# A change to a kernel

A Trainium2 kernel in raw Bass. Each change is traced through the code before it is run; then its result is given, and at the end why.

## The inputs

From the reference program:

~~~python
kernel_name = 'mk_conv_preact_d4_conv_nchw384_r2_9b6290'
~~~

The reference program's inputs, by name, type and shape:

~~~text
x: float32 [16, 192, 32, 32]
L0_conv_w_large: float32 [192, 1, 13, 13]
L0_conv_w_small: float32 [192, 1, 3, 3]
L0_conv_g_l: float32 [192]
L0_conv_b_l: float32 [192]
L0_conv_m_l: float32 [192]
L0_conv_v_l: float32 [192]
L0_conv_g_s: float32 [192]
L0_conv_b_s: float32 [192]
L0_conv_m_s: float32 [192]
L0_conv_v_s: float32 [192]
L0_conv_g_i: float32 [192]
L0_conv_b_i: float32 [192]
L0_conv_m_i: float32 [192]
L0_conv_v_i: float32 [192]
L1_conv_w_qkv: float32 [576, 192]
L1_conv_b_qkv: float32 [576]
L1_conv_w_proj: float32 [192, 192]
L1_conv_b_proj: float32 [192]
L1_conv_bias_table: float32 [49, 6]
L2_conv_W_proj: float32 [416, 192]
L2_conv_b_proj: float32 [416]
L2_conv_A_log: float32 [192, 16]
L2_conv_D: float32 [192]
L2_conv_dt_bias: float32 [192]
L2_conv_W_out: float32 [192, 192]
L2_conv_b_out: float32 [192]
L3_conv_W_proj: float32 [416, 192]
L3_conv_b_proj: float32 [416]
L3_conv_A_log: float32 [192, 16]
L3_conv_D: float32 [192]
L3_conv_dt_bias: float32 [192]
L3_conv_W_out: float32 [192, 192]
L3_conv_b_out: float32 [192]
~~~

## The kernel

This version passes the check below. Parts that the changes do not touch are left out, as marked.

~~~python
import numpy as np
from contextlib import ExitStack
import concourse.bass as bass
from concourse import mybir
F32 = mybir.dt.float32
BF16 = mybir.dt.bfloat16
ALU = mybir.AluOpType
ACT = mybir.ActivationFunctionType
AX = mybir.AxisListType
TAPS, STRIP, STRIPS, IMAGES = 13, 4, 8, 16
ROWS_PER_WINDOW, WINDOWS = 4, 4
J = 16
STEP, QUAD, QUADS = 12, 4, 3
# ... lines 14 to 20 left out
        self.first = isinstance(it, int) and it == 0 and s == 0
# ... lines 22 to 25 left out
def conv_layer(nc, tag, x_src, x_dst, w, consts):
    ctx = ExitStack()
    with ctx:
        sb = lambda name, shape, dt=F32: ctx.enter_context(nc.sbuf_tensor(f"{tag}_{name}", shape, dt))
        ps = lambda name, shape: ctx.enter_context(nc.psum_tensor(f"{tag}_{name}", shape, F32))
        sem = lambda name: ctx.enter_context(nc.semaphore(f"{tag}_{name}"))
        PIX = STRIP * 32
# ... lines 33 to 37 left out
        xn = sb("xn", [128, 2, STEP, PIX])
# ... lines 39 to 43 left out
        ident = sb("ident", [128, 128])
# ... lines 45 to 55 left out
        room1 = xn[:].rearrange("p a c x -> p (a c x)")
# ... lines 57 to 65 left out
        consts_loaded, weights_step, power_made = sem("consts_loaded"), sem("weights_step"), sem("power_made")
# ... lines 67 to 78 left out
        N_CONSTS = 13
# ... lines 80 to 96 left out
        with nc.Block() as block:
            @block.sync
            def _(sp):
                for r in range(ROWS_PER_WINDOW):
                    sp.dma_start(w_large[TAPS * r:TAPS * (r + 1), :].rearrange("p (j c) -> p j c", j=J),
                                 w["large"][3 - r:3 - r + J].rearrange("j x c -> x j c")).then_inc(consts_loaded, 16)
                    sp.dma_start(w_small[TAPS * r:TAPS * (r + 1), :].rearrange("p (j c) -> p j c", j=6),
                                 w["small"][8 - r:8 - r + 6].rearrange("j x c -> x j c")).then_inc(consts_loaded, 16)
                sp.dma_start(variances[:, :], w["variances"]).then_inc(variances_loaded, 16)
                for t, a in ((scales[:, 0:9 * 192], w["scales"]), (centre, consts["centre"]), (toeplitz_rule, consts["toeplitz_rule"]),
                             (ident[:], consts["ident"]), (strip_avg[:], consts["strip_avg"])):
                    sp.dma_start(t, a).then_inc(consts_loaded, 16)
# ... lines 109 to 133 left out
            def _(pe):
# ... lines 135 to 138 left out
                def transposes(k, q):
                    half, quad = (k.s, q) if q < QUADS else (1 - k.s, 0)
                    slot = (QUADS * k.s + q) % 2
# ... lines 142 to 145 left out
                    for i in range(QUAD):
                        last = nc.tensor.transpose(tr_ps[:, slot, PIX * i:PIX * (i + 1)],
                                                   xn[:, half, QUAD * quad + i, :], ident[:, :])
                    last.then_inc(transposed, 1)
                def build(k, fills):
                    for i in fills:
# ... lines 152 to 159 left out
                        for xi in range(X_PER_FILL):
                            for part, t in enumerate((w_hi_mid, w_low)):
# ... lines 162 to 165 left out
                def convolve(k, q):
                    slot = (QUADS * k.s + q) % 2
# ... lines 168 to 172 left out
                    for i in range(QUAD):
                        for o in range(WINDOWS):
                            first = 4 * (WINDOWS - 1 - o)
                            last = nc.tensor.matmul(out_ps[:, slot, PIX * i:PIX * (i + 1)],
                                                    strips_t[slot][:, i, IMAGES * o:IMAGES * o + 128],
# ... lines 178 to 192 left out
                pe.wait_ge(consts_loaded, 16 * N_CONSTS)
# ... lines 194 to 217 left out
            def _(dve):
# ... lines 219 to 246 left out
                def normalise(pair, half, cs):
                    for g in range(2):
                        gg = 2 * half + g
                        last = nc.vector.tensor_scalar(
                            xn[:, half, GROUP_CH * g:GROUP_CH * (g + 1), :].rearrange("p c x -> p (c x)"),
# ... lines 252 to 254 left out
                def strips(k, q):
                    slot = (QUADS * k.s + q) % 2
# ... lines 257 to 259 left out
                    t = tr_ps[:, slot, :].rearrange("p (c m) -> p c m", c=QUAD)
                    nc.vector.tensor_copy(strips_t[slot][0:64, :, 2 * IMAGES:2 * IMAGES + 128], t[64:128, :, :])
                    nc.vector.tensor_copy(strips_t[slot][64:128, :, IMAGES:IMAGES + 128], t[0:64, :, :]).then_inc(strips_made, 1)
                def add(k, q):
                    slot = (QUADS * k.s + q) % 2
# ... lines 265 to 268 left out
                    nc.vector.tensor_tensor(view, out_ps[:, slot, :].rearrange("p (c x y) -> p c y x", c=QUAD, y=STRIP),
# ... lines 270 to 290 left out
                def prepare():
# ... lines 292 to 300 left out
                    dve.wait_ge(consts_loaded, 16 * N_CONSTS)
# ... lines 302 to 365 left out
        self.first = isinstance(it, int) and it == 0 and s == 0
    def count(self, per_batch, more):
        return self.it * (2 * per_batch) + (self.s * per_batch + more)
CHUNK = 96
# ... lines 370 to 372 left out
TILES_S = 2 * S_STEPS
OWN = ["x.2", "dx.1", "dx.2"]
TURN = 9
def fill_order(first, last):
    slots = {
        1: ["x.2"], 2: ["dx.1"], 3: ["norm"], 5: ["tail.0"], 6: ["dx.2"], 8: ["tail.1"], 9: ["tail.2"], 11: ["de.0"],
# ... lines 379 to 388 stand in the diff
    def __init__(self, it, per_pair, offset):
        self.number = it * per_pair + offset
        self.static_first = isinstance(self.number, int) and self.number == 0
class Pass(Batch):
    def __init__(self, it, s, layer):
        super().__init__(it, s)
        self.layer = layer
def ssm_layers(nc, x_src, x_dst, w2, w3, consts, images):
    tag, ws, its = "ssm", (w2, w3), images // 2
# ... lines 398 to 400 left out
    with ctx:
        sb = lambda name, shape, dt=F32: ctx.enter_context(nc.sbuf_tensor(f"{tag}_{name}", shape, dt))
        ps = lambda name, shape: ctx.enter_context(nc.psum_tensor(f"{tag}_{name}", shape, F32))
        sem = lambda name: ctx.enter_context(nc.semaphore(f"{tag}_{name}"))
        C, L, HALF = CHUNK, 1024, 512
        x = sb("x", [C, 2, L])
        x_res = sb("x_res", [128, 3, HALF])
        o_sb = sb("o_sb", [128, 3, HALF])
        xn = sb("xn", [C + 1, 2, 2, HALF])
        delta = sb("delta", [128, 3, HALF])
        relu = sb("relu", [128, HALF])
        dx = sb("dx", [128, HALF])
# ... lines 413 to 423 left out
        w_delta = [sb(f"w_delta_{i}", [C + 1, 2, 192]) for i in range(2)]
        w_x = [sb(f"w_x_{i}", [C + 1, 2, 192]) for i in range(2)]
        w_bc = [sb(f"w_bc_{i}", [C + 1, 2, 64]) for i in range(2)]
        w_out = [sb(f"w_out_{i}", [128, 3, 3, 128]) for i in range(2)]
        d_skip = [sb(f"d_skip_{i}", [128, 3]) for i in range(2)]
        a_neg = sb("a_neg", [128, 2, 24])
        b_out = [sb(f"b_out_{i}", [128, 3]) for i in range(2)]
        ident = sb("ident", [128, 128])
        lane = sb("lane", [128, 64])
        state_sum = sb("state_sum", [128, 64])
        group_avg = sb("group_avg", [C, C])
        stats = sb("stats", [C, 4, 6])
        moments = sb("moments", [C, 2, 2])
        mean_sq = sb("mean_sq", [C, 2])
        g_neg_mean = sb("g_neg_mean", [C, 2])
        g_mean_sq = sb("g_mean_sq", [C, 2])
        g_sq_eps = sb("g_sq_eps", [C, 2])
        var_eps = sb("var_eps", [C, 2])
        rstd = sb("rstd", [C, 2])
        shift = sb("shift", [C, 2])
        minus_half = sb("minus_half", [C, 2])
        eps = sb("eps", [C, 1])
        u_ps = ps("u_ps", [128, U_RING, 2, HALF])
# ... lines 447 to 453 stand in the diff
        out_stored = sem("out_stored")
        c_stored = sem("c_stored")
        c_store_seen = sem("c_store_seen")
        c_loaded = [sem(f"c_loaded{q}") for q in range(4)]
        rep_loaded = [sem(f"rep_loaded{db}") for db in range(3)]
        filled = sem("filled")
# ... lines 460 to 487 left out
            return isinstance(n.it, int) and n.it == 2 * its - 1 and n.s == 1
        def before(n):
            return at(n.it, 0, n.layer) if n.s else at(n.it - 1, 1, n.layer)
        def after(n):
            return at(n.it, 1, n.layer) if n.s == 0 else at(n.it + 1, 0, n.layer)
        def slots(n):
# ... lines 494 to 501 stand in the diff
                    offset = len(FIRST_FILLS) - EARLY + n.s * per + len(flat(slots(n)))
                    return Fill(n.it, 2 * per, offset + int(name[5:]))
            else:
                host = n if name in OWN else before(n)
            offset = len(FIRST_FILLS) - (0 if host.first else EARLY) + host.s * per
            return Fill(host.it, 2 * per, offset + flat(slots(host)).index(name))
# ... lines 508 to 514 left out
        def schedule(eng, prologue, early, late, tail):
# ... lines 516 to 533 left out
            tail(at(2 * its - 1, 1))
        def image(t, n):
            return t[n.layer][n.count(1, -n.layer * images)]
        def of_half(t, g):
            return t.rearrange("p (a g k j) -> p g a k j", a=4, g=2, k=4, j=32)[:, g]
        def by_lane(t):
            return t.rearrange("p (k a j) -> p a k j", k=4, a=4, j=32)
        def in_order(t):
# ... lines 542 to 548 stand in the diff
                def load(n):
                    sp.dma_start(x[:, :, :], image(sources, n).rearrange("(c p) h w -> p c (h w)", p=C)).then_inc(x_loaded, 16)
                def load_residual(n):
                    for g in range(2):
                        for q in range(3):
                            sp.dma_start(x_res[64 * g:64 * g + 64, q, :].rearrange("p (a z) -> p a z", a=4),
                                         res_rows(image(sources, n), g)[:, q]).then_inc(res_loaded, 16)
# ... lines 556 to 561 left out
                def store_c(n):
                    await_drained(sp, fill(n, "bc"))
# ... lines 564 to 573 left out
                def load_delta(n, db):
                    sp.wait_ge(delta_made, n.count(3, db + 1))
                    if db == 2 and not n.first:
                        sp.sem_inc(delta_seen, 1)
                        sp.wait_ge(decay_made, n.count(TILES_S, 0))
                        sp.sem_inc(rep_free, 1)
                    for g in range(2):
                        for par in range(2):
                            sp.dma_start(delta_rep[64 * par:64 * par + 64, db, :].rearrange("p (a g z) -> p g a z", a=4, g=2)[:, g],
# ... lines 583 to 613 stand in the diff
                        store(before(n))
                    if not is_last(n) and not is_last(m):
                        sp.wait_ge(xn_made, m.count(1, 1))
                        load(after(m))
                    if not n.first:
                        sp.wait_ge(out_stored, n.count(96, 0))
                        load_residual(n)
                    if not is_last(n):
                        store_c(m)
                        load_delta(m, 0)
# ... lines 624 to 628 left out
                        load_delta(m, 1)
                        load_c(m, 1)
                def tail(n):
                    store(n)
                    sp.wait_ge(out_stored, n.count(96, 96))
                schedule(sp, prologue, early, late, tail)
            @block.tensor
            def _(pe):
                def fill_u(n, w):
                    s, win = divmod(w, 2)
                    db, npq = divmod(s, 4)
                    if npq == 0 and win == 0:
                        await_drained(pe, fill(n, f"dx.{db}"))
# ... lines 642 to 657 left out
                def sum_states(n, s):
# ... lines 659 to 662 left out
                    for npi in range(2):
                        for g in range(2):
                            last = nc.tensor.matmul(y_ps[64 * g:64 * g + 64, :], state_sum[:, :],
# ... lines 666 to 668 left out
                def norm(n):
                    pe.wait_ge(mean_squared, n.count(1, 1))
                    nc.tensor.matmul(scratch[0:C, 0:2], group_avg[:, :], moments[:, :, 0], start=True, stop=True)
                    nc.tensor.matmul(scratch[0:C, 2:4], group_avg[:, :], moments[:, :, 1], start=True, stop=False)
                    nc.tensor.matmul(scratch[0:C, 2:4], group_avg[:, :], mean_sq[:, :], start=False,
                                     stop=True).then_inc(filled, 1)
                def project(n, wt, db):
                    pe.wait_ge(xn_made, n.count(1, 1))
                    for ci in range(2):
                        for g in range(2):
                            last = nc.tensor.matmul(scratch[64 * g:64 * g + 64, :], wt[n.layer][:, ci, 64 * db:64 * db + 64],
                                                    xn[:, ci, g, :], start=(ci == 0), stop=(ci == 1))
                    last.then_inc(filled, 1)
                def project_bc(n):
                    pe.wait_ge(xn_made, n.count(1, 1))
                    for ci in range(2):
                        for i in range(4):
                            which, g = divmod(i, 2)
                            last = nc.tensor.matmul(scratch[32 * i:32 * i + 32, :], w_bc[n.layer][:, ci, 32 * which:32 * which + 32],
                                                    xn[:, ci, g, :], start=(ci == 0), stop=(ci == 1))
                    last.then_inc(filled, 1)
                def turn_b(n):
                    pe.wait_ge(bc_kept, n.count(1, 1))
                    pe.sem_inc(rows_seen, 1)
                    for k in range(4):
                        last = nc.tensor.transpose(scratch[:, 64 * k:64 * k + 64], b_rows[:, 128 * k:128 * k + 128], ident[0:64, 0:64])
                    last.then_inc(filled, 1)
                def turn_dx(n, db):
                    pe.wait_ge(dx_made, n.count(3, db + 1))
                    for k in range(4):
                        last = nc.tensor.transpose(scratch[:, 128 * k:128 * k + 128], dx[:, 128 * k:128 * k + 128],
                                                   ident[:, :])
                    last.then_inc(filled, 1)
# ... lines 702 to 707 stand in the diff
                    last.then_inc(filled, 1)
                def make(n, name):
                    kind, _, i = name.partition(".")
                    await_bank(fill(n, name))
                    if kind == "norm":
                        norm(n)
                    elif kind == "de":
                        project(n, w_delta, int(i))
                    elif kind == "x":
                        project(n, w_x, int(i))
                    elif kind == "bc":
                        project_bc(n)
                    elif kind == "bt":
                        turn_b(n)
                    elif kind == "dx":
                        turn_dx(n, int(i))
                    else:
# ... lines 725 to 731 stand in the diff
                    fill_u(n, 0)
                    fill_u(n, 1)
                def part(n, windows):
                    for w in windows:
                        if w == TURN:
                            make_slot(n, w)
                        if w + 2 < S_WINDOWS:
                            fill_u(n, w + 2)
                        elif not is_last(n):
                            fill_u(after(n), w + 2 - S_WINDOWS)
                        if w % 2 == 0:
                            if w >= 4:
                                sum_states(n, w // 2 - 2)
                            elif not n.first:
                                sum_states(before(n), w // 2 + S_STEPS - 2)
                        if w != TURN:
                            make_slot(n, w)
                def early(n):
                    part(n, range(TURN))
                def late(n):
                    part(n, range(TURN, S_WINDOWS))
                def tail(n):
                    sum_states(n, S_STEPS - 2)
# ... lines 755 to 761 stand in the diff
                def exps(n, s):
                    db, npq = divmod(s, 4)
                    if npq == 0:
                        act.wait_ge(rep_loaded[db], n.count(64, 64))
                    for npi in range(2):
                        if not (n.first and s < 2):
                            act.wait_ge(scanned, n.count(SCANS, 4 * (s - 2) + 3 + npi))
                        col = 8 * db + 2 * npq + npi
                        nc.scalar.activation(decay[:, 2 * (s % 2) + npi, :], delta_rep[:, db, :], ACT.Exp,
                                             scale=a_neg[:, n.layer, col:col + 1]).then_inc(decay_made, 1)
# ... lines 772 to 774 left out
                def take_norm(n):
                    f = fill(n, "norm")
                    k = n.count(3, 0)
                    await_fill(act, f)
                    nc.scalar.activation(g_neg_mean[:, :], scratch[0:C, 0:2], ACT.Copy, scale=-1.0).then_inc(norm_step, 1)
                    nc.scalar.activation(g_sq_eps[:, :], scratch[0:C, 2:4], ACT.Identity,
# ... lines 781 to 789 left out
                def normalise(n):
                    act.wait_ge(shift_made, n.count(1, 1))
                    for ci in range(2):
                        for g in range(2):
                            last = nc.scalar.activation(by_lane(xn[0:C, ci, g, :]), of_half(x[:, ci, :], g), ACT.Identity,
                                                        scale=rstd[:, ci:ci + 1], bias=shift[:, ci:ci + 1])
                    last.then_inc(xn_made, 1)
                def take_delta(n, db):
                    f = fill(n, f"de.{db}")
                    k = n.count(6, 2 * db)
                    await_fill(act, f)
                    nc.scalar.activation(in_order(delta[:, db, :]), by_lane(scratch[:, :]), ACT.Abs)
                    if not (n.first and db == 0):
                        act.wait_ge(delta_made, n.count(3, db))
                    nc.scalar.activation(in_order(relu[:, :]), by_lane(scratch[:, :]), ACT.Relu).then_inc(drained, 1)
                    await_drained(act, f)
                    nc.scalar.activation(delta[:, db, :], delta[:, db, :], ACT.Exp, scale=-1.0).then_inc(soft_step, 1)
                    act.wait_ge(soft_step, k + 1)
                    nc.scalar.activation(delta[:, db, :], delta[:, db, :], ACT.Ln, bias=1.0).then_inc(soft_step, 1)
                def take_bc(n):
                    f = fill(n, "bc")
# ... lines 811 to 814 left out
                def take_b(n):
                    f = fill(n, "bt")
                    await_fill(act, f)
                    nc.scalar.activation(b_t[:, :], scratch[:, 0:256], ACT.Copy).then_inc(drained, 1)
                def take_x(n, db):
                    f = fill(n, f"x.{db}")
                    await_fill(act, f)
                    nc.scalar.activation(in_order(y_sb[:, n.s, db, :]), by_lane(scratch[:, :]), ACT.Copy,
                                         scale=d_skip[n.layer][:, db:db + 1])
                    if not (n.first and db == 0):
                        act.wait_ge(dx_made, n.count(3, db))
                    nc.scalar.activation(x_kept[:, :], scratch[:, :], ACT.Copy).then_inc(drained, 1)
                def take_dx(n, db):
                    f = fill(n, f"dx.{db}")
                    await_fill(act, f)
                    nc.scalar.activation(dx_t[:, n.s, db, :, :].rearrange("p k m -> p (k m)"), scratch[:, :],
                                         ACT.Copy).then_inc(drained, 1)
                def take_output(n, q):
# ... lines 833 to 844 stand in the diff
                            take_delta(of, int(i))
                        elif kind == "bc":
                            take_bc(of)
                        elif kind == "bt":
                            take_b(of)
                        elif kind == "x":
                            take_x(of, int(i))
# ... lines 852 to 872 stand in the diff
                    if s < S_STEPS - 1:
                        exps(n, s + 1)
                    elif not last:
                        exps(after(n), 0)
                    if s == 1 and not last:
                        square_mean(after(n))
# ... lines 879 to 881 left out
                    if s == 3 and not last:
                        normalise(after(n))
                def early(n):
                    for s in range(TURN // 2 + 1):
                        step(n, s)
                def late(n):
                    for s in range(TURN // 2 + 1, S_STEPS):
                        step(n, s)
                def tail(n):
# ... lines 891 to 897 stand in the diff
                schedule(act, prologue, early, late, tail)
            @block.vector
            def _(dve):
                def scan(n, s, win, npi):
                    k = n.count(SCANS, 4 * s + npi)
                    if npi == 0:
# ... lines 904 to 927 left out
                def diagonals(n, npq):
                    if npq == 0:
                        await_drained(dve, fill(n, "bt"))
                    b = b_t[:, :].rearrange("p (c m) -> p c m", c=16)[:, :, 2 * npq:2 * npq + 2]
                    b = b[:, :, None, :].to_broadcast([128, 16, 32, 2])
                    m = lane[:, :].rearrange("p (j i) -> p j i", i=2)[:, None, :, :].to_broadcast([128, 16, 32, 2])
                    nc.vector.tensor_tensor(b_diag[:, npq].rearrange("p c a (j i) -> p (c a) j i", i=2), b, m,
                                            ALU.mult).then_inc(diag_made, 1)
                def keep_y(n, db):
                    dve.wait_ge(y_summed, n.count(S_STEPS, 4 * db + 4))
                    nc.vector.tensor_tensor(y_sb[:, n.s, db, :], y_ps[:, :], y_sb[:, n.s, db, :], ALU.add).then_inc(y_kept, 1)
                def prologue(n):
                    nc.vector.memset(minus_half[:, :], -0.5)
                    nc.vector.memset(eps[:, :], 1e-5).then_inc(consts_made, 1)
# ... lines 942 to 948 stand in the diff
                        diagonals(n, npq)
                def window(n, w):
                    last = is_last(n)
                    scan(n, w // 2, w % 2, 0)
                    if w in (17, 19, 21, 23) and not last:
                        diagonals(after(n), w // 2 - 8)
                    scan(n, w // 2, w % 2, 1)
                    if w == 3 and not n.first:
                        keep_y(before(n), 2)
                    if w in (11, 19):
                        keep_y(n, w // 8 - 1)
                    if not last:
                        if w < 2:
                            channel_stats(after(n), w)
                        if w == 2:
                            channel_moments(after(n))
# ... lines 965 to 970 left out
                def tail(n):
                    keep_y(n, 2)
                schedule(dve, prologue, early, late, tail)
            @block.gpsimd
            def _(pool):
# ... lines 976 to 987 left out
                def finish_delta(n, db):
                    pool.wait_ge(soft_step, n.count(6, 2 * db + 2))
                    nc.gpsimd.tensor_tensor(delta[:, db, :], relu[:, :], delta[:, db, :], ALU.add).then_inc(delta_made, 1)
                def make_dx(n, db):
                    pool.wait_ge(delta_made, n.count(3, db + 1))
                    await_drained(pool, fill(n, f"x.{db}"))
                    view = lambda t: t.rearrange("p (k a j) -> p k a j", k=4, a=4, j=32)
                    d = delta[:, db, :].rearrange("p (a k j) -> p k a j", a=4, k=4, j=32)
                    if db:
                        await_fill(pool, fill(n, f"dx.{db - 1}"))
                    elif not n.first:
                        await_fill(pool, fill(before(n), "dx.2"))
                    nc.gpsimd.tensor_tensor(view(dx[:, :]), view(x_kept[:, :]), d, ALU.mult).then_inc(dx_made, 1)
                def add_residual(n, q):
                    if q == 0:
                        pool.wait_ge(res_loaded, n.count(96, 96))
                    await_drained(pool, fill(n, f"tail.{q}"))
# ... lines 1005 to 1016 stand in the diff
                    if s == 1 and not last:
                        power(after(n))
                    if s in (2, 4, 5) and not n.first:
                        add_residual(before(n), (2, 4, 5).index(s))
                    if not last:
                        if s in (6, 8, 9):
                            finish_delta(after(n), (6, 8, 9).index(s))
                        if s in (7, 10):
                            make_dx(after(n), s // 10)
# ... lines 1026 to 1031 left out
                def tail(n):
# ... lines 1033 to 1035 left out
                schedule(pool, prologue, early, late, tail)
HEADS, HEAD = 6, 32
WIN, PAD, SIDE = 7, 3, 32
TILE_H, TILE_W = 8, 16
TILES = [(ty, tx) for ty in (0, 3, 1, 2) for tx in (0, 1)]
# ... lines 1041 to 1054 left out
    first = 512 * tx + 128 * ty
    return slice(first, first + 128)
def attention(nc, tag, x_src, x_dst, w, consts, batches):
    L, HALF = 1024, 512
    ctx = ExitStack()
    with ctx:
        sb = lambda name, shape, dt=F32: ctx.enter_context(nc.sbuf_tensor(f"{tag}_{name}", shape, dt))
        ps = lambda name, shape: ctx.enter_context(nc.psum_tensor(f"{tag}_{name}", shape, F32))
        sem = lambda name: ctx.enter_context(nc.semaphore(f"{tag}_{name}"))
        x = sb("x", [CHUNK, 2, L])
        x_res = sb("x_res", [CHUNK, 2, L])
        xn = sb("xn", [CHUNK, 2, L])
# ... lines 1067 to 1075 left out
        P_SLOTS = 3
# ... lines 1077 to 1087 left out
        group_avg = sb("group_avg", [CHUNK, CHUNK])
        ident = sb("ident", [128, 128])
        ones = sb("ones", [128, HEAD])
# ... lines 1091 to 1114 left out
        consts_loaded, consts_made = sem("consts_loaded"), sem("consts_made")
# ... lines 1116 to 1135 left out
        class Use:
            def __init__(self, n, offset):
                self.unit = (A_FILLS * n.s + offset) % 2
                self.number = n.it * (2 * A_FILLS) + (A_FILLS * n.s + offset)
                self.before = n.it * A_FILLS + (A_FILLS * n.s + offset) // 2
                self.none_before = isinstance(self.before, int) and self.before == 0
# ... lines 1142 to 1158 left out
        def await_unit(pe, f):
            if not f.none_before:
                pe.wait_ge(drained[f.unit], f.before)
# ... lines 1162 to 1167 left out
        def await_drained(eng, f):
            eng.wait_ge(drained[f.unit], f.before + 1)
        def after(n):
            return ZERO if n is None else (Batch(n.it, 1) if n.s == 0 else Batch(n.it + 1, 0))
        def before(n):
            return Batch(n.it, 0) if n.s else Batch(n.it - 1, 1)
        def schedule(eng, prologue, main, tail):
# ... lines 1175 to 1183 left out
            tail(Batch(last_pair + 1, 0))
# ... lines 1185 to 1190 left out
        N_CONSTS = 11
# ... lines 1192 to 1194 left out
        with nc.Block() as block:
            @block.sync
            def _(sp):
                sp.dma_start(x[:, :, :], src[0]).then_inc(x_loaded, 16)
                for t, a in ((w_qk, w["w_qk"]), (w_v, w["w_v"]), (w_o, w["w_o"]), (b_v, w["b_v"]),
                             (qk_bias, w["b_qk"]), (b_o, w["b_o"]), (qk_scale, consts["qk_scale"]),
                             (group_avg, consts["group_avg"]), (ident, consts["ident"]),
                             (floor, consts["floor"]), (ln_pad, consts["ln_pad"])):
                    sp.dma_start(t[:], a).then_inc(consts_loaded, 16)
                sp.dma_start(mask_room[0], consts["masks"][:, 0, :]).then_inc(masks_loaded, 16)
                sp.dma_start(mask_room[1], consts["masks"][:, 1, :]).then_inc(masks_loaded, 16)
                sp.dma_start(den_sel_room, consts["den_sel"]).then_inc(masks_loaded, 16)
# ... lines 1207 to 1210 left out
                def move_parts(n):
                    m = after(n)
                    q, k = 0, 1
                    for part, (t, made, k_made, places) in enumerate((
# ... lines 1215 to 1222 left out
                        if part == 0 and n is not None and not n.first:
                            sp.wait_ge(group_done, before(n).count(2, 2))
# ... lines 1225 to 1228 left out
                def move_rows(n):
                    m = after(n)
# ... lines 1231 to 1239 left out
                def store(n_next):
                    await_all(sp, [(drained[f.unit], f.before + 1) for f in (out_use(n_next, 0), out_use(n_next, 1))])
# ... lines 1242 to 1262 left out
            def _(pe):
                def norm(n):
# ... lines 1265 to 1267 left out
                    nc.tensor.matmul(work[0:CHUNK, f.unit, 0, 0:4], group_avg[:, :],
                                     moments[:, :, :].rearrange("p a b -> p (a b)"), start=True,
                                     stop=True).then_inc(filled, 1)
                def project(n):
                    m = after(n)
                    pe.wait_ge(xn_made, m.count(1, 1))
                    for j in range(3):
                        f = project_use(n, j)
                        await_unit(pe, f)
                        for half in range(2):
                            for c in range(2):
                                last = nc.tensor.matmul(work[:, f.unit, half, :], w_qk[:, c, 128 * j:128 * (j + 1)],
                                                        xn[:, c, half * HALF:(half + 1) * HALF],
                                                        start=(c == 0), stop=(c == 1))
                        last.then_inc(filled, 1)
                    for j in range(4):
                        f = project_use(n, 3 + j)
                        await_unit(pe, f)
                        for i in range(2):
                            for c in range(2):
                                last = nc.tensor.matmul(work[:, f.unit, i, 0:192], xn[:, c, tile_at(TILES[2 * j + i])], w_v[:, c, :],
                                                        start=(c == 0), stop=(c == 1))
                        last.then_inc(filled, 1)
                def scores(f, m, g, i, on_a, on_b, off_a, off_b, rows):
                    await_unit(pe, f)
                    for k, (ti, hh) in enumerate(units(i)):
                        tx = TILES[ti][1]
                        head = GROUP * g + hh
                        r0, r1, own, size, cols = halo(TILES[ti])
                        out = work[:, f.unit, k, :]
                        for part in range(2):
                            for on, off, r, first in ((on_a, off_a, 128, True), (on_b, off_b, rows, False)):
                                tokens = image(off[m.s][0:r, head, :])
                                last = nc.tensor.matmul(
                                    out[:, 0:own] if part == 0 else out[:, own:size], on[m.s][0:r, head, tile_at(TILES[ti])],
# ... lines 1303 to 1305 left out
                def pass_a(n):
                    m = after(n)
# ... lines 1308 to 1313 left out
                def values(n, g, i):
                    slot = i % P_SLOTS
                    pe.wait_ge(probs_made, n.count(24, UNIT_PAIRS * g + i + 1))
                    for part in range(2):
                        for k, (ti, hh) in enumerate(units(i)):
                            tx = TILES[ti][1]
                            r0, r1, own, size, cols = halo(TILES[ti])
                            head = GROUP * g + hh
                            p = probs[:, slot, k, 0:own] if part == 0 else \
                                probs[:, slot, k, own:size].rearrange("p (y x) -> p y x", x=PAD)
                            for to, rows, by in ((acc, quadrant(hh), v[n.s][:, ti, HEAD * head:HEAD * (head + 1)]),
                                                 (acc_den, quadrant(DEN_AT[hh]), ones[:, :])):
# ... lines 1326 to 1349 left out
                def v_made(n):
                    f = project_use(None if n.first else before(n), 6)
                    return drained[f.unit], f.before + 1
# ... lines 1353 to 1364 left out
                def to_row_layout(n):
                    f = rows_use(n)
                    await_unit(pe, f)
                    pe.wait_ge(max_step, after(n).count(5, 5))
                    for g in range(2):
                        last = nc.tensor.transpose(work[0:120, f.unit, g, 0:128],
                                                   to_rows[:, g, :, :].rearrange("p a b -> p (a b)"), ident[:, :])
                    last.then_inc(filled, 1)
                def prologue():
                    norm("start")
                    project(None)
                    pass_a(None)
                    norm(None)
                    to_row_layout(None)
                def main(n):
# ... lines 1380 to 1386 left out
                    if has(n, 2):
                        norm(n)
# ... lines 1389 to 1391 left out
                pe.wait_ge(consts_loaded, 16 * N_CONSTS)
# ... lines 1393 to 1395 left out
            def _(act):
                def normalise(m):
                    act.wait_ge(norm_step, m.count(7, 7))
                    if not m.first:
                        f = project_use(None if is_static(m, 1) else before(before(m)), 6)
                        await_fill(act, f)
                    for c in range(2):
                        last = nc.scalar.activation(image(xn[:, c, :]), x[:, c, :].rearrange("p (y s x) -> p s y x", s=2, x=TILE_W), ACT.Identity,
                                                    scale=rstd[:, c:c + 1], bias=shift[:, c:c + 1])
                    last.then_inc(xn_made, 1)
                def take_qk(n):
                    m = after(n)
# ... lines 1408 to 1419 left out
                def middle_part(n):
                    act.wait_ge(rest_made, after(n).count(3, 3))
# ... lines 1422 to 1443 left out
                def padding_terms(n):
                    act.wait_ge(max_step, after(n).count(5, 3))
                    nc.scalar.activation(pad_exp[:, :, :, :], pad_arg[:, :, :, :], ACT.Exp).then_inc(pad_made, 1)
                def take_rows(n):
                    f = rows_use(n)
                    await_fill(act, f)
                    if n is not None:
                        act.wait_ge(rows_stored, after(n).count(32, 0))
                    nc.scalar.activation(rows_bf[:, :, :], work[0:120, f.unit, :, 0:128], ACT.Copy).then_inc(rows_made, 1)
                    act.wait_ge(rows_made, after(n).count(1, 1))
# ... lines 1454 to 1477 left out
                act.wait_ge(consts_loaded, 16 * N_CONSTS)
# ... lines 1479 to 1481 left out
            def _(dve):
# ... lines 1483 to 1514 left out
                def take_v(n):
                    m = after(n)
                    if n is not None and not n.first:
                        dve.wait_ge(group_done, before(n).count(2, 2))
# ... lines 1519 to 1523 left out
                def copy_stacks(n, part):
                    m = after(n)
# ... lines 1526 to 1531 left out
                def maxima(n):
                    m = after(n)
# ... lines 1534 to 1550 left out
                    if n is not None:
                        await_fill(dve, rows_use(None if n.first else before(n)))
                    nc.vector.tensor_scalar(m_hi[:], m_max[:], -1.0, None, ALU.mult).then_inc(max_step, 1)
                    dve.wait_ge(max_step, m.count(5, 2))
                    nc.vector.scalar_tensor_tensor(flat(m_lo), flat(m_max), -1.0, flat(m_hi), ALU.mult, ALU.subtract)
# ... lines 1556 to 1564 left out
                def flat(t):
                    return t[:].rearrange("p a b c -> p (a b c)")
                def split_padding(n):
                    m = after(n)
# ... lines 1569 to 1599 left out
                def prologue():
                    norm_stats(ZERO)
                    dve.wait_ge(consts_loaded, 16 * N_CONSTS)
# ... lines 1603 to 1615 left out
                def main(n):
                    if not n.first:
                        divide(before(n), 1)
# ... lines 1619 to 1634 left out
                def tail(n_next):
                    divide(before(n_next), 1)
                    residual(n_next)
                nc.vector.memset(minus_half[:, :], -0.5)
                nc.vector.memset(ones[:, :], 1.0).then_inc(consts_made, 1)
                schedule(dve, prologue, main, tail)
            @block.gpsimd
            def _(pool):
                def split(n):
                    m = after(n)
# ... lines 1645 to 1666 left out
def shape_constants():
    p = np.arange(128)
    out = {}
    out["state_sum"] = (p[:, None] % 64 == np.arange(64)[None, :]).astype(np.float32)
    out["lane"] = np.repeat(p[:, None] % 32 == np.arange(32)[None, :], 2, 1).astype(np.float32)
    out["ones"] = np.ones((1, 2, 2, 512), np.float32)
    g = np.arange(96) // 6
    out["group_avg"] = ((g[:, None] == g[None, :]) / 6.0).astype(np.float32)
# ... lines 1675 to 1687 left out
    out["qk_scale"] = np.stack([np.full(128, 32 ** -0.5), np.ones(128), np.where(p < 64, 32 ** -0.5, 1.0)], 1).astype(np.float32)
    out["ident"] = np.eye(128, dtype=np.float32)
# ... lines 1690 to 1699 left out
    r, dx = np.divmod(np.arange(52), 13)
    centre = (dx[:, None] == 6) & (5 + np.arange(6)[None, :] == 6 + r[:, None])
    out["centre"] = np.repeat(centre.astype(np.float32), 192, 1)
    rule = np.zeros((116, 4, 63), np.float32)
    for base in (0, 64):
        rule[base:base + 52] = (r[:, None, None] == np.arange(4)[None, :, None]) & (dx[:, None, None] == np.arange(63)[None, None] - 25)
# ... lines 1706 to 1718 left out
def ssm_weights(W_proj, b_proj, A_log, D, dt_bias, W_out, b_out):
# ... lines 1720 to 1724 left out
    of = np.concatenate([384 + b_order.reshape(-1), 400 + np.arange(16)])
    w_bc, b_bc = np.zeros((64, 192), np.float32), np.zeros(64, np.float32)
    w_bc[at], b_bc[at] = W_proj[of], b_proj[of]
# ... lines 1728 to 1731 left out
    return {
        "w_delta": chunks(W_proj[192:384], b_proj[192:384], dt_bias),
        "w_x": chunks(W_proj[0:192], b_proj[0:192], nothing),
        "w_bc": chunks(w_bc, b_bc, nothing[0:64]),
        "d_skip": np.ascontiguousarray(np.tile(D.reshape(3, 64).T, (2, 1))),
        "w_out": out_blocks.reshape(128, 3, 3, 128),
        "a_log": np.ascontiguousarray(A_log.reshape(3, 64, 8, 2).transpose(3, 1, 0, 2).reshape(128, 24)),
        "b_out": np.ascontiguousarray(np.tile(b_out.reshape(3, 64).T, (2, 1))),
    }
def attention_weights(w_qkv, b_qkv, w_proj, b_proj):
    chunks = lambda w: np.ascontiguousarray(w.T.reshape(2, 96, w.shape[0]).transpose(1, 0, 2))
    order = np.concatenate([np.arange(0, 128), np.arange(192, 320), np.arange(128, 192), np.arange(320, 384)])
    return {
        "w_qk": chunks(w_qkv[order]),
# ... lines 1746 to 1748 left out
        "b_qk": np.ascontiguousarray(b_qkv[order].reshape(3, 128).T),
        "b_o": np.ascontiguousarray(b_proj.reshape(2, 96).T),
    }
def program(nc, x, out, weights, consts):
    between = [nc.dram_tensor(f"x_after_l{i}", list(x.shape), F32).ap() for i in range(2)]
    conv_layer(nc, "l0", x, between[0], weights["l0"], consts)
    attention(nc, "l1", between[0], between[1], weights["l1"], consts, x.shape[0])
    ssm_layers(nc, between[1], out, weights["l2"], weights["l3"], consts, x.shape[0])
def kernel(**inputs):
    import concourse.bacc as bacc
    from concourse.bass_utils import run_bass_kernel_spmd
    a = {name: np.ascontiguousarray(value) for name, value in inputs.items()}
    of = lambda layer, names: [a[f"{layer}_conv_{name}"] for name in names.split()]
    weights = {
        "l0": conv_weights(*of("L0", "w_large w_small g_l b_l m_l v_l g_s b_s m_s v_s g_i b_i m_i v_i")),
        "l1": attention_weights(*of("L1", "w_qkv b_qkv w_proj b_proj")),
        "l2": ssm_weights(*of("L2", "W_proj b_proj A_log D dt_bias W_out b_out")),
        "l3": ssm_weights(*of("L3", "W_proj b_proj A_log D dt_bias W_out b_out")),
# ... lines 1767 to 1773 left out
    w = {layer: {k: dram(f"{layer}_{k}_in", v) for k, v in named.items()} for layer, named in weights.items()}
    consts = {k: dram(f"const_{k}", v) for k, v in shape_constants().items()}
    out = nc.dram_tensor("out", a["x"].shape, F32, kind="ExternalOutput").ap()
    program(nc, x, out, w, consts)
    return run_bass_kernel_spmd(nc, [arrays], core_ids=[0]).results[0]["out"]
~~~

## The check

Each version is built for the chip and then run in the instruction-level simulator with its race detector on. The run must end, and the outputs must be finite and agree with the reference within bounds. A version can fail by a data race, a semaphore race, a deadlock, NaN or inf, wrong values, a read of memory that it has not written, or a refusal by the build. The simulator fills memory that was never written with NaN and refuses most reads of bytes that still belong to an earlier tile. The race detector takes semaphore waits and drains, with what follows from them, as order. Queue order serves between TensorE's matmuls and transposes, except in the row-tile case below; on another engine it does not order a compute instruction's write after an earlier compute instruction's read, whatever the distance. It also counts as data races, when nothing orders them, two engines on one PSUM bank and 32-partition quadrant, reads included; two matmuls from different row tiles of one tiling mode into one bank and quadrant; and two Pool instructions in which different Q7 cores both read or both write the same 16 partitions, the cores being counted from each operand's start partition. A wait on an engine's compute instruction covers its earlier compute instructions. Most reads of SBUF or PSUM bytes last written under another tensor's name are refused, padding included.

## Change 1, to the kernel above

~~~diff
--- before.py
+++ after.py
@@ -379,10 +379,15 @@
         13: ["bc"], 14: ["bt"], 15: ["x.0"], 17: ["de.1"], 19: ["de.2"], 20: ["dx.0"], 21: ["x.1"],
     }
     keep = lambda f: not first if f in OWN or f.startswith("tail") else not last
-    return {slot: [f for f in names if keep(f)] for slot, names in slots.items()}
+    order = {slot: [f for f in names if keep(f)] for slot, names in slots.items()}
+    if first:
+        for slot, name in FIRST_SLOTS.items():
+            order[slot] = [name] + order.get(slot, [])
+    return {slot: order[slot] for slot in sorted(order)}
 def flat(slots):
     return [f for names in slots.values() for f in names]
-FIRST_FILLS = ["norm", "de.0", "de.1", "de.2", "bc", "bt", "x.0", "x.1", "dx.0", "x.2", "dx.1", "dx.2"]
+FIRST_FILLS = ["norm", "de.0", "bc", "x.0", "bt", "dx.0"]
+FIRST_SLOTS = {0: "own.de.1", 1: "own.x.1", 4: "own.dx.1", 5: "own.de.2", 6: "own.x.2", 8: "own.dx.2"}
 MAIN_FILLS = flat(fill_order(False, False))
 EARLY = len(MAIN_FILLS) - len(flat(fill_order(True, False)))
 class Fill:
@@ -447,7 +452,7 @@
         y_ps = ps("y_ps", [128, HALF])
         scratch = ps("scratch", [128, HALF])
         c_dram = nc.dram_tensor(f"{tag}_c_by_state", [2, 16, L], F32).ap()
-        consts_loaded = sem("consts_loaded")
+        first_loaded, rest_loaded = sem("first_loaded"), sem("rest_loaded")
         consts_made = sem("consts_made")
         x_loaded = sem("x_loaded")
         res_loaded = sem("res_loaded")
@@ -494,8 +499,10 @@
             return fill_order(n.first, is_last(n))
         def fill(n, name):
             per = len(MAIN_FILLS)
+            if n.first and name in FIRST_FILLS:
+                return Fill(0, 2 * per, FIRST_FILLS.index(name))
             if n.first and not name.startswith("tail"):
-                return Fill(0, 2 * per, FIRST_FILLS.index(name))
+                return Fill(0, 2 * per, len(FIRST_FILLS) + flat(slots(n)).index("own." + name))
             if name.startswith("tail"):
                 host = after(n)
                 if is_last(n):
@@ -542,7 +549,11 @@
             return t.rearrange("p (a k j) -> p a k j", a=4, k=4, j=32)
         def res_rows(t, g):
             return t.rearrange("(q c) h w -> c q (h w)", c=64).rearrange("c q (a g z) -> g c q a z", a=4, g=2)[g]
-        N_CONSTS = 19
+        N_FIRST, N_REST = 14, 15
+        def of_slot(n, name):
+            if name.startswith("own."):
+                return n, name[4:]
+            return (before(n) if name.startswith("tail") else n if name in OWN else after(n)), name
         with nc.Block() as block:
             @block.sync
             def _(sp):
@@ -583,31 +594,32 @@
                                          delta[64 * g:64 * g + 64, db, :].rearrange("p (a z) -> p a z", a=4)).then_inc(rep_loaded[db], 16)
                 def prologue(n):
                     load(n)
-                    for t, a in ((group_avg, consts["group_avg"]), (lane, consts["lane"]), (ident, consts["ident"]),
-                                 (state_sum, consts["state_sum"])):
-                        sp.dma_start(t[:], a).then_inc(consts_loaded, 16)
+                    sp.dma_start(group_avg[:], consts["group_avg"]).then_inc(first_loaded, 16)
+                    sp.dma_start(xn[C:C + 1, :, :, :], consts["ones"]).then_inc(first_loaded, 16)
+                    for t, a in ((w_delta, ws[0]["w_delta"]), (w_bc, ws[0]["w_bc"])):
+                        sp.dma_start(t[0][0:C], a[0:C]).then_inc(first_loaded, 16)
+                        sp.dma_start(t[0][C:C + 1], a[C:C + 1]).then_inc(first_loaded, 16)
+                    for t, a in ((w_delta, ws[1]["w_delta"]), (w_bc, ws[1]["w_bc"]), (w_x, ws[1]["w_x"])):
+                        sp.dma_start(t[1][0:C], a[0:C]).then_inc(rest_loaded, 16)
+                        sp.dma_start(t[1][C:C + 1], a[C:C + 1]).then_inc(rest_loaded, 16)
+                    sp.dma_start(d_skip[1][:], ws[1]["d_skip"]).then_inc(rest_loaded, 16)
                     for i, w in enumerate(ws):
-                        sp.dma_start(a_neg[:, i, :], w["a_log"]).then_inc(consts_loaded, 16)
-                        for t, a in ((w_delta, w["w_delta"]), (w_bc, w["w_bc"]), (w_x, w["w_x"]), (d_skip, w["d_skip"]),
-                                     (w_out, w["w_out"]), (b_out, w["b_out"])):
-                            sp.dma_start(t[i][:], a).then_inc(consts_loaded, 16)
-                    sp.dma_start(xn[C:C + 1, :, :, :], consts["ones"]).then_inc(consts_loaded, 16)
+                        sp.dma_start(w_out[i][:], w["w_out"]).then_inc(rest_loaded, 16)
+                        sp.dma_start(b_out[i][:], w["b_out"]).then_inc(rest_loaded, 16)
                     sp.wait_ge(xn_made, 1)
                     load(after(n))
                     load_delta(n, 0)
-                    load_delta(n, 1)
                     store_c(n)
                     sp.wait_ge(c_stored, 32)
                     load_c(n, 0)
                     load_c(n, 1)
-                    load_delta(n, 2)
                 def early(n):
                     load_c(n, 2)
                     load_c(n, 3)
                     if n.first:
+                        load_delta(n, 1)
                         load_residual(n)
-                    else:
-                        load_delta(n, 2)
+                    load_delta(n, 2)
                 def late(n):
                     m = after(n)
                     if not n.first:
@@ -702,6 +714,8 @@
                 def project_out(n, q):
                     if q == 0:
                         pe.wait_ge(y_kept, n.count(3, 3))
+                        if n.first:
+                            pe.wait_ge(rest_loaded, 16 * N_REST)
                     for db in range(3):
                         last = nc.tensor.matmul(scratch[:, :], w_out[n.layer][:, db, q, :], y_sb[:, n.s, db, :],
                                                 start=(db == 0), stop=(db == 2))
@@ -725,7 +739,7 @@
                         project_out(n, int(i))
                 def make_slot(n, slot):
                     for name in slots(n).get(slot, ()):
-                        make(before(n) if name.startswith("tail") else n if name in OWN else after(n), name)
+                        make(*of_slot(n, name))
                 def prologue(n):
                     for name in FIRST_FILLS:
                         make(n, name)
@@ -755,7 +769,7 @@
                     sum_states(n, S_STEPS - 1)
                     for q in range(3):
                         make(n, f"tail.{q}")
-                pe.wait_ge(consts_loaded, 16 * N_CONSTS)
+                pe.wait_ge(first_loaded, 16 * N_FIRST)
                 schedule(pe, prologue, early, late, tail)
             @block.scalar
             def _(act):
@@ -833,12 +847,14 @@
                     f = fill(n, f"tail.{q}")
                     if q == 0 and not n.first:
                         act.wait_ge(res_added, n.count(3, 0))
+                    if q == 0 and n.first:
+                        act.wait_ge(rest_loaded, 16 * N_REST)
                     await_fill(act, f)
                     nc.scalar.activation(o_sb[:, q, :], scratch[:, :], ACT.Identity, bias=b_out[n.layer][:, q:q + 1]).then_inc(drained, 1)
                 def take_slot(n, slot):
                     for name in slots(n).get(slot, ()):
+                        of, name = of_slot(n, name)
                         kind, _, i = name.partition(".")
-                        of = n if name in OWN else after(n)
                         if kind == "norm":
                             take_norm(of)
                         elif kind == "de":
@@ -852,21 +868,16 @@
                         elif kind == "dx":
                             take_dx(of, int(i))
                         else:
-                            take_output(before(n), int(i))
+                            take_output(of, int(i))
                 def prologue(n):
                     square_mean(n)
                     take_norm(n)
                     normalise(n)
-                    for db in range(3):
-                        take_delta(n, db)
+                    take_delta(n, 0)
                     take_bc(n)
+                    take_x(n, 0)
                     take_b(n)
-                    take_x(n, 0)
-                    take_x(n, 1)
                     take_dx(n, 0)
-                    take_x(n, 2)
-                    take_dx(n, 1)
-                    take_dx(n, 2)
                     exps(n, 0)
                 def step(n, s):
                     last = is_last(n)
@@ -891,7 +902,15 @@
                     for q in range(3):
                         take_output(n, q)
                 nc.scalar.preload_act_table_set("natural_log_exp_and_others")
-                act.wait_ge(consts_loaded, 16 * N_CONSTS)
+                for i, w in enumerate(ws):
+                    act.dma_start(a_neg[:, i, :], w["a_log"]).then_inc(first_loaded, 16)
+                act.dma_start(ident[:], consts["ident"]).then_inc(first_loaded, 16)
+                act.dma_start(lane[:], consts["lane"]).then_inc(first_loaded, 16)
+                act.dma_start(w_x[0][0:C], ws[0]["w_x"][0:C]).then_inc(first_loaded, 16)
+                act.dma_start(w_x[0][C:C + 1], ws[0]["w_x"][C:C + 1]).then_inc(first_loaded, 16)
+                act.dma_start(d_skip[0][:], ws[0]["d_skip"]).then_inc(first_loaded, 16)
+                act.dma_start(state_sum[:], consts["state_sum"]).then_inc(first_loaded, 16)
+                act.wait_ge(first_loaded, 16 * N_FIRST)
                 act.wait_ge(consts_made, 1)
                 nc.scalar.activation(a_neg[:, :, :], a_neg[:, :, :], ACT.Exp).then_inc(consts_made, 1)
                 act.wait_ge(consts_made, 3)
@@ -942,7 +961,7 @@
                     channel_stats(n, 0)
                     channel_stats(n, 1)
                     channel_moments(n)
-                    dve.wait_ge(consts_loaded, 16 * N_CONSTS)
+                    dve.wait_ge(first_loaded, 16 * N_FIRST)
                     dve.wait_ge(consts_made, 2)
                     nc.vector.tensor_scalar(a_neg[:, :, :], a_neg[:, :, :], -1.0, None, ALU.mult).then_inc(consts_made, 1)
                     for npq in range(4):
@@ -1005,12 +1024,14 @@
                     nc.gpsimd.tensor_tensor(x_res[:, q, :], x_res[:, q, :], o_sb[:, q, :], ALU.add).then_inc(res_added, 1)
                 def prologue(n):
                     power(n)
-                    for db in range(3):
-                        finish_delta(n, db)
-                    for db in range(3):
-                        make_dx(n, db)
+                    finish_delta(n, 0)
+                    make_dx(n, 0)
                 def step(n, s):
                     last = is_last(n)
+                    if n.first and s in (0, 3):
+                        finish_delta(n, 1 if s == 0 else 2)
+                    if n.first and s in (1, 4):
+                        make_dx(n, 1 if s == 1 else 2)
                     apply_c(n, s)
                     if s == 0 and not n.first:
                         make_dx(n, 2)
~~~

### Trace

1. The hunks in order, without judgement.
 - `fill_order`, `FIRST_FILLS`, `FIRST_SLOTS`: the first pass makes 6 fills in the prologue and 6 `own.` fills in slots 0, 1, 4, 5, 6, 8 of the PSUM bank `scratch`.
 - Semaphores: `consts_loaded` becomes `first_loaded` and `rest_loaded`.
 - `fill`: new numbering for the first pass.
 - `N_FIRST, N_REST = 14, 15`, and `of_slot`.
 - SP prologue: loads split between the two semaphores; rows 0:C and C of `w_delta`, `w_bc`, `w_x` come separately; `load_delta` 1 and 2 move to `early`.
 - `project_out`: wait on `rest_loaded` for the first pass.
 - `make_slot`, PE start wait: `of_slot` and `first_loaded`.
 - ACT: `take_output` wait, `take_slot` via `of_slot`, shorter prologue, eight DMAs issued from ACT.
 - DVE: wait renamed.
 - Pool: `finish_delta` and `make_dx` for db 1, 2 move to steps 0, 3 and 1, 4.

2. Fill numbering. `MAIN_FILLS` holds x.2, dx.1, norm, tail.0, dx.2, tail.1, tail.2, de.0, bc, bt, x.0, de.1, de.2, dx.0, x.1: 15. With first=True, three OWN names and three tails go, leaving 9, and 6 `own.` names come back: 15. So EARLY = 0. The first pass takes numbers 6 to 20, and a host with s = 1 starts at 6 - 0 + 15 = 21. Is a lookup by name ambiguous? `index("own." + name)` and `index(name)` look for different strings, so "de.1" of the next pass and "own.de.1" stay apart. Numbering closes.

3. Count of `first_loaded`. SP: `group_avg` 1, `ones` row of `xn` 1, then `w_delta` and `w_bc` with two DMAs each, 4. That is 6. ACT: `a_neg` twice, `ident`, `lane`, `w_x[0]` two, `d_skip[0]`, `state_sum`: 8. The sum is 14, which gives 224 against `16 * N_FIRST` = 224. Two queues raise one semaphore, but the wait is for the whole total, and only the whole total means everything landed, as the Trainium skill's DMA page says of shared semaphores. This closes.

4. Count of `rest_loaded`. The name is new, so every increment stands in the diff. `for t, a in ((w_delta, ws[1][...]), (w_bc, ...), (w_x, ...))` has 3 trips of two DMAs: 6. `d_skip[1]`: 1. `for i, w in enumerate(ws)`, two trips, `w_out[i]` and `b_out[i]`: 4. The sum is 11, so the semaphore ends at 176. The waits ask `16 * N_REST` = 16 * 15 = 240. Could the difference of 4 be hidden elsewhere? The old 19 was 4 + 2 * 7 + 1: per layer `a_neg`, `w_delta`, `w_bc`, `w_x`, `d_skip`, `w_out`, `b_out`. The new tally of DMAs is 14 + 11 = 25. Six weight tensors are cut in two (three kinds times two layers), so 19 + 6 = 25 DMAs exist, not 29. All 25 have been placed. No DMA raises its semaphore by more than 16. So 240 is never reached.

5. Who meets that wait? `project_out(n, 0)` with n.first: `pe.wait_ge(rest_loaded, 16 * N_REST)`. It is reached from `make_slot`, slot 5 of the second pass, name "tail.0", where `of_slot` gives `before(n)`, the first pass. The ACT side has the same wait in `take_output(of, 0)`. Is `n.first` static there? `first` is `isinstance(it, int) and it == 0 and s == 0`, so it needs the second pass traced with an integer `it`. The body of `schedule` is left out. But `fill` and `take_output`'s `not n.first` guard each single out the first pass from its successor's code, which has effect only if pair 0 is traced with integers. So PE stops at window 5 of the second pass, and ACT at its own slot 5.

6. Does anything fail earlier in the first pass? Trace of the chain. PE prologue makes norm, de.0, bc, x.0, bt, dx.0; ACT prologue takes norm, de.0, bc, x.0, bt, dx.0 in the same order. Pool does `power`, `finish_delta(n, 0)`, `make_dx(n, 0)`, whose wait on the drain of x.0 is met. SP does `load_delta(n, 0)` after `delta_made` 1, then `store_c` after bc is drained. No cycle.

7. First pass, slots 0 and 1. `own.de.1`: `take_delta(n, 1)` waits `delta_made` >= 1 before overwriting `relu`, met by Pool's prologue. Pool step 0 `finish_delta(n, 1)` waits `soft_step` 4. `own.x.1`: `take_x(n, 1)` waits `dx_made` >= 1 before overwriting `x_kept`. Pool step 1 `make_dx(n, 1)` waits for `delta_made` 2, the drain of x.1, and the fill of dx.0 before writing `dx`. `own.dx.1` at slot 4 waits `dx_made` 2. All ordered by printed waits.

8. Deadlines. `fill_u` for db 1 starts with s = 4, window 8, issued at w = 6; `await_drained` of dx.1 has its fill at slot 4. db 2 is window 16, issued at w = 14; dx.2 is at slot 8. `exps` for s = 4 runs in step 3 and needs `rep_loaded[1]` >= 64; `load_delta(n, 1)` issues four DMAs of 16 in `early`, after `load_c(n, 2)` and `load_c(n, 3)`. Their bodies are only partly shown, so whether they delay it cannot be settled; any cycle there would be the same kind of failure.

9. Is `xn` overwritten too soon? `normalise(after(n))` runs in ACT step 3 and has no wait on PE of its own. The last readers in the first pass are `own.de.2` (slot 5) and `own.x.2` (slot 6). ACT draining slot 6 earlier on its own stream would put an `await_fill` before the write. The lines that call `take_slot` (879 to 881) are left out, but they stand before `normalise` in the step, and slot 6 is window 6, that is s = 3. Probably ordered; the printed lines do not prove it.

10. Operands. The split DMAs write partitions 0 to 95 and row 96 of 97-row tensors, under their own names, and PE reads layer 0 only after `first_loaded`. Layer 1's weights have no other wait than `rest_loaded`, and PE meets that before any layer 1 projection if layer 0 goes first. ACT may issue DMAs. Nothing is refused here.

11. Weighing. The certain fault is the pair 240 asked, 176 delivered, on every schedule: PE and ACT halt in the second pass of the scan layers and the other engines stop behind them. The possible fault on `xn` in step 9 would show earlier as a data race, but the slot order speaks against it. The forecast is a hang on `rest_loaded`.

Verdict before the run: it deadlocks (chance of passing: 3 in 100).

### Result

The version deadlocked.

~~~text
DeadlockException: Deadlock detected!
simulate(): machine quiescent with 18 timeline(s) still parked — deadlock:
  The program has branches, so an instruction said to be still to come may never run.
  Core 0: ACT is stuck at I-22734 (EventSemaphore, just before kernel.py:853): ssm_rest_loaded (Sem160) is 176 and must be >= 240. Everything found on this core that adds to it has run; SP I-9289 (DMACopy, kernel.py:608) is the last in program order.
  Core 0: PE is stuck at I-11584 (Matmult, kernel.py:720): ssm_rest_loaded (Sem160) is 176 and must be >= 240. Everything found on this core that adds to it has run; SP I-9289 (DMACopy, kernel.py:608) is the last in program order.
  Core 0: DVE is stuck at I-24643 (EventSemaphore, just before kernel.py:933): ssm_u_filled (Sem193) is 128 and must be >= 132. PE I-11618 (Matmult, kernel.py:665) would add 1, but comes 32 instructions after I-11584, where PE is stuck; 1023 more instructions would add to it.
  Core 0: PL is stuck at I-27093 (TensorTensor, kernel.py:1024): ssm_drained (Sem175) is 24 and must be >= 25. ACT I-22735 (Activation, kernel.py:853) would add 1, but comes 1 instruction after I-22734, where ACT is
~~~

## Why change 1 failed

Another version passed the same check. Against the failing version:

~~~diff
--- before.py
+++ after.py
@@ -549,7 +549,7 @@
             return t.rearrange("p (a k j) -> p a k j", a=4, k=4, j=32)
         def res_rows(t, g):
             return t.rearrange("(q c) h w -> c q (h w)", c=64).rearrange("c q (a g z) -> g c q a z", a=4, g=2)[g]
-        N_FIRST, N_REST = 14, 15
+        N_FIRST, N_REST = 14, 11
         def of_slot(n, name):
             if name.startswith("own."):
                 return n, name[4:]
~~~

The change splits the constant loads over `first_loaded` and `rest_loaded` and sets `N_FIRST, N_REST = 14, 15`. `rest_loaded` is a new name, and all its increments are printed in the SP prologue. The loop over `w_delta`, `w_bc` and `w_x` of layer 1 issues 3 * 2 = 6 DMAs, `d_skip[1]` is 1, and `w_out[i]` and `b_out[i]` for two layers are 4. That makes 11 DMAs of 16, so the semaphore stops at 176. `pe.wait_ge(rest_loaded, 16 * N_REST)` in `project_out` and the same wait in `take_output` ask for 240.

The message gives these values, 176 against 240, and says that everything found that adds to the semaphore has run. PE stops before the output projection of the first pass and ACT before its bias activation. Pool then lacks the 25th `drained`, which the activation behind ACT's wait would add, and DVE lacks `u_filled` 132, which PE would add later.

The rule comes from code and message: a wait for more than all increments together never ends. `N_FIRST, N_REST = 14, 11` makes the wait equal 176. This is a cure, because the wait still covers every one of the 11 loads. A chip would hang too: the Trainium skill's page on debugging hangs names unsatisfiable semaphore waits as a cause.

The trace in hindsight. Step 4 decided it: 6 + 1 + 4 = 11 DMAs, 176 against 240. Its cross-check holds too: 14 + 11 = 25 DMAs, which is 19 + 6 for the six split tensors. Step 5 named both waits, and the message shows PE and ACT stuck at them; it inferred the static `n.first` because the body of `schedule` is left out, and the stall confirms that inference.

One detail is false: step 8 calls the bodies of the `load_c` calls partly shown, but no line of `load_c` is printed. Step 8 therefore rested on left-out code, and step 9 on the left-out lines before `normalise` in `step`. The passing version changes only the constant, so it keeps the `xn` order doubted in step 9 and passed the check with its race detector on; that doubt and the one about `load_delta(n, 1)` close for the simulator, while a chip was not run.

To carry over. When one load semaphore is split in two and some tensors are loaded in pieces, count the DMAs on each new semaphore loop by loop and compare each count with the constant in its wait.
